# Two gated cross-attention and feed-forward layers over a batch

A Trainium2 kernel in raw Bass, and a series of changes to it. Each change is traced through the code, then its result is given.

Five engine queues run an attention phase and then a row-wise phase, both software-pipelined over the batch index. In the attention phase each `body` of the Tensor, Vector and Scalar queues has steps `u` from 0 to 23, and one body works on several neighbouring batches at once. The Tensor queue issues scores, `attend` calls and named jobs that share the PSUM tensors `misc` and `aux`; `s_full` and `s_free` count each job as filled and as copied out. Operands for the scores are split into three bf16 parts and stacked by DMA into `q6` and `k6`. Semaphores with per-batch counts order the engines and the DMAs, and two-slot buffers alternate with the parity `par` and `opp`.

## The inputs

The reference program's inputs, by name, type and shape:

~~~text
x: float32 [32, 256, 256]
ctx_2048: float32 [32, 120, 512]
mask_BxS2_if0: int32 [32, 120]
g_xattn: float32 [2]
g_ffn: float32 [2]
L0_xattn_w_qkv: float32 [768, 256]
L0_xattn_w_proj: float32 [256, 256]
L0_xattn_b_proj: float32 [256]
L0_ffn_weight: float32 [256, 256]
L0_ffn_bias: float32 [256]
L1_xattn_W_in: float32 [256, 256]
L1_xattn_b_in: float32 [256]
L1_xattn_g_res: float32 [256]
L1_xattn_g_init: float32 [512]
L1_ffn_rhs: float32 [256, 256]
~~~

## The kernel

This version passes the check below. Parts that the changes do not touch are left out, as marked.

~~~python
import math
from contextlib import ExitStack
import concourse.bass as bass
from concourse import mybir
F32 = mybir.dt.float32
BF16 = mybir.dt.bfloat16
I32 = mybir.dt.int32
ALU = mybir.AluOpType
ACT = mybir.ActivationFunctionType
AX = mybir.AxisListType
def flamingo_two_layers(
    nc: bass.Bass,
    x: bass.AP,
    ctx_2048: bass.AP,
    patch_lens: bass.AP,
    g_xattn: bass.AP,
    g_ffn: bass.AP,
    w_qkv: bass.AP,
    w_proj: bass.AP,
    b_proj: bass.AP,
    w_ternary: bass.AP,
    b_ternary: bass.AP,
# ... lines 23 to 28 left out
):
    NB, S, C = x.shape
    NP, CC = ctx_2048.shape[1:]
    P = 128
    T = S // P
    KT = C // P
    H = 16
    D = C // H
    HU = H // 2
    KEYS = S + NP
    KEYP = 3 * P
    NKT = KEYP // P
    FC = S + KEYS
    SLOTS = 6
    KR = SLOTS * D
    KM = KR + 3
    VW = 32
    HG = 4
    NG = H // HG
    HS = NG * NKT * 2
    SR = 3
    PR = 8
    assert HS % SR == 0 and HS % PR == 0 and H * T % HS == 8
    SCALE = D ** -0.5
    LN_EPS = 1e-5
    RMS_EPS = 1e-5
    ROUND = 1.5 * 2.0 ** 23
    DT = -math.log(-math.expm1(-0.001))
    BCOEF = math.exp(-0.001)
    assert (S, C, T, KT) == (256, 256, 2, 2) and NP <= P and CC == 2 * C
    Q_PART = [0, 0, 1, 1, 0, 2]
    K_PART = [0, 1, 0, 1, 2, 0]
    powers_dram = nc.dram_tensor("powers", (NB, NP, S), F32, kind="Internal").ap()
    input_dram = nc.dram_tensor("recurrence_input", (NB, NP, C), F32, kind="Internal").ap()
    x_rows = x.rearrange("b (t p) c -> b p t c", p=P)
    out_rows = out.rearrange("b (t p) c -> b p t c", p=P)
    with ExitStack() as ctx:
        def sb(name, shape, dt=F32):
            return ctx.enter_context(nc.sbuf_tensor(name, shape, dt))
        def ps(name, shape, dt=F32):
            return ctx.enter_context(nc.psum_tensor(name, shape, dt))
        def sem(name):
            return ctx.enter_context(nc.semaphore(name))
# ... lines 72 to 147 left out
        KON = 4 * HU * KEYP // 2
        ONES_PAIR = 1.0 + 0x3F80 * 2.0 ** -23
        def again(lo, n, shape):
            return stage[:, lo:lo + n].rearrange(shape, t=T, c=C)
# ... lines 152 to 239 left out
        def wait(e, semaphore, value):
            if not isinstance(value, int) or value > 0:
                e.wait_ge(semaphore, value)
        def own_wait(e, semaphore, value):
            e.wait_ge(semaphore, value)
            e.sem_inc(s_waits)
        def live(b):
            return not isinstance(b, int) or 0 <= b < NB
        JOBS = {
            "xT": (0, 0, 1, 2), "q": (0, 2, 4, 2), "proj": (0, 8, 4, -1), "k": (0, 13, 4, 2), "v": (0, 18, 4, 1),
            "ends": (1, 2, 1, 1), "o3": (1, 4, 1, -1), "aT": (1, 6, 1, -1), "neg1": (1, 8, 1, 0), "o0": (1, 10, 1, 0),
            "kcT": (1, 14, 1, 2), "o1": (1, 16, 1, 0), "neg0": (1, 20, 1, 1), "o2": (1, 22, 1, 0),
        }
        FIRST, LAST = -3, NB
        LOOP0, LOOP1 = 2, NB - 6
        def job_no(b, name):
            bank, at = JOBS[name][:2]
            mine = [(u, off) for m, u, _, off in JOBS.values() if m == bank]
            if isinstance(b, int):
                n = sum(live(i + off) for i in range(FIRST, b) for _, off in mine)
                return n + sum(live(b + off) for u, off in mine if u < at)
            return (b - LOOP0) * len(mine) + job_no(LOOP0, name)
        def wait_full(e, b, name):
            e.wait_ge(s_full[JOBS[name][0]], job_no(b, name) + 1)
        def wait_taken(e, b, name):
            e.wait_ge(s_free[JOBS[name][0]], job_no(b, name) + 1)
        def own_wait_full(e, b, name):
            own_wait(e, s_full[JOBS[name][0]], job_no(b, name) + 1)
        def own_wait_taken(e, b, name):
            own_wait(e, s_free[JOBS[name][0]], job_no(b, name) + 1)
        def maxima_of(u):
            for j in range(H * T * u // HS, H * T * (u + 1) // HS):
                yield (0, 12 + j // T, j % T) if j < 4 * T else (1, j // T - 4, j % T)
        def iterations(e, body, setup={}):
            for b in range(FIRST, LOOP0):
                body(b // 2, b % 2)
                if b in setup:
                    setup[b]()
            with e.Fori(LOOP0 // 2, LOOP1 // 2) as i:
                body(i, 0)
                body(i, 1)
            for b in range(LOOP1, LAST + 1):
                body(b // 2, b % 2)
        N_CONST = 21
        N_EARLY = 17
        N_W0 = 6
        N_W = 9
        STACK = 2 * SLOTS * 16
        block = ctx.enter_context(nc.Block())
        def sync_attention(sp):
# ... lines 290 to 314 left out
            def stack(B, par, m):
                r = 2 * par + m
                U = B * 2 + m
                wait(sp, s_st, (U - 3) * (HS // 2))
                for part, steps in ((0, 1), (1, 3), (2, 4)):
                    sp.wait_ge(s_split, U * 4 + steps)
                    for slot in range(SLOTS):
                        rows = slice(slot * D, slot * D + D)
                        if Q_PART[slot] == part:
                            sp.dma_start(q6[rows, r, :, :], parts[:, m, part, 0:S]).then_inc(d_stack[r], 16)
                        if K_PART[slot] == part:
                            sp.dma_start(k6[rows, r, :, 0:KEYS], parts[:, m, part, S:FC]).then_inc(d_stack[r], 16)
            def body(i, par):
                b, opp = i * 2 + par, 1 - par
                if live(b + 5):
                    sp.wait_ge(s_stat0, (b + 4) * 4)
                    sp.dma_start(xs[:, b + 5, :, :], x_rows[b + 5]).then_inc(d_x[opp], 16)
                if live(b + 1):
                    own_wait(sp, s_plug, (b + 1) * 5 + 5)
                    sp.dma_start(powers_dram[b + 1], gath[0:NP, opp, :]).then_inc(d_dep[opp], 16)
                    own_wait(sp, s_u, (b + 1) * 4 + 4)
                    sp.dma_start(input_dram[b + 1], u_in[0:NP, opp, :]).then_inc(d_dep[opp], 16)
                if live(b + 2):
                    stack(b + 2, par, 0)
                if live(b + 3) and live(b + 1):
                    own_wait(sp, s_vcx, b + 2)
                    sp.wait_ge(s_u, (b + 1) * 4 + 3)
                    sp.dma_start(cx[0:NP, opp, :], ctx_2048[b + 3]).then_inc(d_cx[opp], 16)
                if live(b + 2):
                    stack(b + 2, par, 1)
            iterations(sp, body)
        def pool_attention(pool):
            pool.memset(ident[:, :], 0.0).then_inc(s_const, 1)
            pool.memset(identb[:, :], 0.0).then_inc(s_const, 1)
            pool.wait_ge(s_const, 2)
            for m in (ident, identb):
                pool.affine_select(out=m[:, :], in_=m[:, :], compare_op=ALU.not_equal, fill=1.0, base=0,
                                   pattern=[[-1, P]], channel_multiplier=1).then_inc(s_const, 1)
            pool.memset(ones[:, :], 1.0).then_inc(s_const, 1)
            pool.memset(ones2[:, :], 1.0).then_inc(s_const, 1)
            pool.memset(onesb[:, :], 1.0).then_inc(s_const, 1)
            for c, value in enumerate((128.0 - ROUND, -ROUND, -128.0)):
                pool.memset(cst[:, c:c + 1], value).then_inc(s_const, 1)
            pool.memset(mv23[:, :, :, :], 1.0).then_inc(s_const, 1)
            pool.memset(gath[:, :, :], 1.0).then_inc(s_const, 1)
            pool.memset(mhalf[:, :], -0.5).then_inc(s_const, 1)
            pool.iota(iota_i[:, :], pattern=[[1, S]], base=0, channel_multiplier=0).then_inc(s_const, 1)
            pool.iota(iota_pi[:, :], pattern=[[0, 1]], base=0, channel_multiplier=1).then_inc(s_const, 1)
            pool.wait_ge(s_const, 15)
            pool.tensor_copy(iota_s[:, :], iota_i[:, :]).then_inc(s_const, 1)
            pool.tensor_copy(iota_p[:, :], iota_pi[:, :]).then_inc(s_const, 1)
            pool.memset(k6[0:KR, :, :, KEYS:KEYP], 0.0).then_inc(s_const, 1)
            pool.wait_ge(s_const, 18)
            pool.memset(k6_ones[:, KON // 2:], ONES_PAIR).then_inc(s_const, 1)
            pool.wait_ge(s_const, 19)
            pool.memset(v[:, :, :, :, D:VW], 0.0).then_inc(s_const, 1)
            pool.wait_ge(s_const, 20)
            pool.memset(v[:, :, :, :, D:D + 1], 1.0).then_inc(s_const, 1)
            pool.wait_ge(s_set_v, 3)
            def body(i, par):
                b, opp = i * 2 + par, 1 - par
                if live(b + 1):
                    B = b + 1
                    c = B * 4
                    own_wait(pool, s_csq, B + 1)
                    pool.tensor_scalar(csq[0:NP, 1:2], csq[0:NP, 0:1], 1.0 / CC, RMS_EPS, ALU.mult, ALU.add).then_inc(s_u, 1)
                    pool.wait_ge(s_u, c + 1)
                    pool.tensor_tensor(csq[0:NP, 2:3], csq[0:NP, 1:2], mhalf[0:NP, 0:1], ALU.pow).then_inc(s_u, 1)
                    own_wait(pool, s_u, c + 2)
                    if live(b - 1):
                        own_wait(pool, d_dep[opp], (i + (par - 1) // 2) * 32 + 32)
                    pool.tensor_scalar(u_in[0:NP, opp, :], cx[0:NP, opp, 0:C], 0.0, csq[0:NP, 2:3], ALU.add, ALU.mult).then_inc(s_u, 1)
                    pool.wait_ge(s_u, c + 3)
                    pool.tensor_tensor(u_in[0:NP, opp, :], u_in[0:NP, opp, :], ginit[0:NP, :], ALU.mult).then_inc(s_u, 1)
                if live(b + 3):
                    B = b + 3
                    own_wait(pool, s_stat0, (B + 1) * 4)
                    pool.tensor_scalar(rn0[:, 0, :], mv0[:, :, 1], 1.0, LN_EPS, ALU.mult, ALU.add).then_inc(s_rn0, 1)
                    pool.wait_ge(s_rn0, B * 3 + 1)
                    if live(B - 1):
# ... lines 395 to 399 left out
                    for t in range(T):
                        pool.tensor_tensor(xs[:, B, t, :], xs[:, B, t, :], bias_p[:, :], ALU.add).then_inc(s_xb, 1)
                if live(b - 1):
                    own_wait(pool, s_x1, (b - 1) * 7 + 4)
                    pool.tensor_scalar(rs[:, :], mvt[:, :, 1], 1.0, LN_EPS, ALU.mult, ALU.add).then_inc(s_std, 1)
                    own_wait(pool, s_std, (b - 1) * 2 + 1)
                    pool.tensor_tensor(rs1[:, bass.ds((b - 1) * T, T)], rs[:, :], mhalf[:, 0:T], ALU.pow).then_inc(s_std, 1)
                if live(b + 2):
                    for m in range(2):
# ... lines 409 to 413 left out
                        if live(b + 1):
                            own_wait(pool, d_stack[2 * opp + m], (i + (par + 1) // 2) * STACK + STACK)
                        pool.tensor_scalar(parts[:, m, 0, :], f, 1.0, 0.0, ALU.mult, ALU.add).then_inc(s_split, 1)
                        own_wait(pool, s_split, c + 1)
                        pool.tensor_tensor(f, f, parts[:, m, 0, :], ALU.subtract).then_inc(s_split, 1)
                        own_wait(pool, s_split, c + 2)
                        pool.tensor_scalar(parts[:, m, 1, :], f, 1.0, 0.0, ALU.mult, ALU.add).then_inc(s_split, 1)
                        own_wait(pool, s_split, c + 3)
                        pool.tensor_tensor(parts[:, m, 2, :], f, parts[:, m, 1, :], ALU.subtract).then_inc(s_split, 1)
            iterations(pool, body)
        def tensor_attention(pe):
# ... lines 425 to 457 left out
            def body(i, par):
                b, opp = i * 2 + par, 1 - par
                def scores_t(u):
                    g, k, pair = u // (2 * NKT), u // 2 % NKT, u % 2
                    r = 2 * par + 2 * u // HS
                    if u % (HS // 2) == 0:
                        pe.wait_ge(d_neg[r], i * 16 + 16)
                    wait(pe, s_exp, b * HS + u - SR + 1)
                    for j in range(2):
                        h = (g * HG + pair * 2 + j) % HU
                        mm = pe.matmul(st_ps[u % SR][:, j * S:(j + 1) * S], k6[0:KM, r, h, k * P:(k + 1) * P],
                                       q6[0:KM, r, h, :], start=True, stop=True)
                    mm.then_inc(s_st, 1)
                def scores(B, pB, iB, h, t):
                    r = 2 * pB + h // HU
                    if h % HU == 0 and t == 0:
                        pe.wait_ge(d_stack[r], iB * STACK + STACK)
                    wait(pe, s_red, (B * H + h) * T + t - 1)
                    pe.matmul(ms_ps[t][:, 0:KEYS], q6[0:KR, r, h % HU, t * P:(t + 1) * P],
                              k6[0:KR, r, h % HU, 0:KEYS], start=True, stop=True).then_inc(s_ms, 1)
                def attend(B, pB, w):
                    g, k = w // NKT, w % NKT
                    pe.wait_ge(s_exp, B * HS + 2 * w + 2)
                    if k == 0:
                        wait(pe, s_oT, B * NG + g)
                    if w == 0:
                        wait_taken(pe, B - 1, "v")
                    rows = P if k < T else NP
                    for j in range(HG):
                        mm = pe.matmul(pv_ps[VW * j:VW * (j + 1), 0:S], v[0:rows, pB, k, HG * g + j, :],
                                       probs[0:rows, (2 * w + j // 2) % PR, j % 2 * S:(j % 2 + 1) * S],
                                       start=(k == 0), stop=(k == NKT - 1), skip_group_check=True)
                    mm.then_inc(s_pv, 1)
                def make(name, part, off):
                    bank, _, parts_of, _ = JOBS[name]
                    if part == 0:
                        wait(pe, s_free[bank], job_no(b, name))
                    x0, x1 = part // KT, part % KT
                    if name == "xT":
                        pe.wait_ge(s_xn, (b + 3) * 2)
                        for t in range(T):
                            for k in range(KT):
                                mm = pe.transpose(misc[:, k * S + t * P:k * S + (t + 1) * P],
                                                  xn[:, par, t, k * P:(k + 1) * P], ident[:, :])
                    elif name in ("q", "k"):
                        if name == "q" and part == 0:
                            wait_taken(pe, b, "xT")
                            if not live(b + 1):
                                pe.wait_ge(s_set_v, 4)
                        at = (name == "k") * C + x0 * P
                        mm = pe.matmul(misc[:, x0 * S:(x0 + 1) * S], wqkvT[:, x1, at:at + P], xnT[:, par, x1, :],
                                       start=(x1 == 0), stop=(x1 == KT - 1), skip_group_check=True)
                    elif name == "v":
                        mm = pe.matmul(misc[:, x0 * C:(x0 + 1) * C], xnT[:, opp, x1, x0 * P:(x0 + 1) * P],
                                       wqkvT[:, x1, 2 * C:3 * C], start=(x1 == 0), stop=(x1 == KT - 1), skip_group_check=True)
                    elif name == "proj":
                        if part == 0:
                            wait_taken(pe, b, "aT")
                        mm = pe.matmul(misc[:, x0 * C:(x0 + 1) * C], attnT[:, x1, x0 * P:(x0 + 1) * P],
                                       wprojT[:, x1, :], start=(x1 == 0), stop=(x1 == KT - 1), skip_group_check=True)
                    elif name == "kcT":
                        pe.wait_ge(s_cxp, b + 3)
                        for m in range(2):
                            mm = pe.transpose(aux[:, m * P:m * P + NP], cxp[0:NP, m * P:(m + 1) * P], ident[0:NP, 0:NP])
                    elif name in ("neg0", "neg1"):
                        m = int(name[3])
                        pe.wait_ge(s_negc, ((b + off) * 2 + m) * 4 + 4)
                        for t in range(T):
                            mm = pe.transpose(aux[:, :].bitcast(BF16)[0:3 * HU, t * P:(t + 1) * P],
                                              negp[:, m, t, :, :].rearrange("p a h -> p (a h)"), identb[:, :])
                    elif name[0] == "o":
                        g = int(name[1])
                        pe.wait_ge(s_oT, (b + off) * NG + g + 1)
                        for t in range(T):
                            mm = pe.transpose(aux[:, t * P:(t + 1) * P], oT[:, t * P:(t + 1) * P], ident[:, :])
                    elif name == "aT":
                        wait_taken(pe, b, "o3")
                        for t in range(T):
                            for k in range(KT):
                                mm = pe.transpose(aux[:, k * S + t * P:k * S + (t + 1) * P],
                                                  attn[:, t, k * P:(k + 1) * P], ident[:, :])
                    elif name == "ends":
                        pe.wait_ge(s_hot, b + 2)
                        mm = pe.matmul(aux[0:NP, 0:S], onesb[0:NP, 0:NP], hot[0:NP, :], start=True, stop=True)
                    if part == parts_of - 1:
                        mm.then_inc(s_full[bank], 1)
                def all_scores(which):
                    for nxt, h, t in which:
                        if nxt and live(b + 1):
                            scores(b + 1, opp, i + (par + 1) // 2, h, t)
                        elif not nxt and live(b):
                            scores(b, par, i, h, t)
                for u in range(HS):
                    first, *others = maxima_of(u)
                    if live(b):
                        scores_t(u)
                    all_scores([first])
                    if u == 1 and live(b - 1):
                        attend(b - 1, opp, NG * NKT - 1)
                    elif u % 2 and u > 1 and live(b):
                        attend(b, par, (u - 3) // 2)
                    for name, (_, at, n, off) in JOBS.items():
                        if at <= u < at + n and live(b + off):
                            make(name, u - at, off)
                    all_scores(others)
            iterations(pe, body, {-2: setup})
        def vector_attention(dve):
            dve.memset(k6_ones[:, 0:KON // 2], ONES_PAIR).then_inc(s_k6, 1)
            dve.wait_ge(d_w0, N_W0 * 16)
            dve.wait_ge(s_const, N_EARLY)
            dve.wait_ge(s_set_a, 1)
            for vec, gate in ((bias_p, 0), (bias_0, 2)):
                dve.tensor_scalar(vec[:, :], vec[:, :], tg[:, gate:gate + 1], None, ALU.mult).then_inc(s_set_v, 1)
            dve.tensor_scalar(ginit[:, :], ginit[:, :], BCOEF, None, ALU.mult).then_inc(s_set_v, 1)
            def weights_qkv():
                dve.wait_ge(s_set_pe, 1)
                for k in range(KT):
                    for a in range(4):
                        dve.tensor_copy(wqkvT[:, k, a * P:(a + 1) * P].rearrange("p (d h) -> p d h", h=HU),
                                        st_ps[k][:, a * P:(a + 1) * P].rearrange("p (h d) -> p d h", d=D))
                    ins = dve.tensor_copy(wqkvT[:, k, 2 * C:], st_ps[2][:, k * C:(k + 1) * C])
                ins.then_inc(s_set_v, 1)
            def setup():
                dve.wait_ge(d_w, N_W * 16)
                dve.tensor_copy(lens[:, :], lens_i[:, :]).then_inc(s_set_v, 1)
                dve.wait_ge(s_set_v, 5)
                dve.tensor_tensor_scan(ends[:, :], ones[0:NB, 0:NP], lens[:, :], -1.0, ALU.mult, ALU.add).then_inc(s_set_v, 1)
                dve.wait_ge(s_set_v, 6)
                dve.tensor_scalar(lens[:, :], ends[:, :], 0.0, float(S), ALU.is_lt, ALU.mult).then_inc(s_set_v, 1)
                dve.wait_ge(s_set_v, 7)
                dve.tensor_tensor(ends[:, :], ends[:, :], lens[:, :], ALU.add).then_inc(s_set_v, 1)
                dve.wait_ge(s_set_pe, 3)
                dve.tensor_copy(wprojT[:, :, :], ms_ps[0][:, :].rearrange("p (k c) -> p k c", c=C)).then_inc(s_set_v, 1)
# ... lines 591 to 594 left out
                dve.tensor_copy(endsT[0:NP, :], st_ps[0][0:NP, 0:NB]).then_inc(s_set_v, 1)
                dve.tensor_reduce(small[:, 0:1], st_w0, AX.XY, ALU.add, apply_absolute_value=True).then_inc(s_set_v, 1)
                dve.wait_ge(s_set_pe, 4)
                w1t = pv_ps[:, :].rearrange("p (k c) -> p k c", c=C)
# ... lines 599 to 614 left out
                dve.wait_ge(s_set_v, 20)
                dve.tensor_scalar(st_in, st_in, -127.0, ROUND, ALU.max, ALU.add).then_inc(s_set_v, 1)
                dve.wait_ge(s_set_v, 21)
                dve.tensor_scalar(w1b, st_in, -ROUND, None, ALU.add).then_inc(s_set_v, 1)
                dve.tensor_scalar(st_proj, st_w0, small[:, 6:7], None, ALU.is_gt).then_inc(s_set_v, 1)
                dve.tensor_scalar(st_w0, st_w0, small[:, 7:8], None, ALU.is_lt).then_inc(s_set_v, 1)
# ... lines 621 to 627 left out
            def body(i, par):
                b, opp = i * 2 + par, 1 - par
                def maximum(B, h, t):
                    m = h // HU
                    if h % HU == 0 and t == 0 and live(B - 1):
                        dve.wait_ge(s_negc, ((B - 1) * 2 + m) * 4 + 4)
                    dve.wait_ge(s_ms, (B * H + h) * T + t + 1)
                    dve.tensor_reduce(neg[:, m, t, h % HU:h % HU + 1], ms_ps[t][:, 0:KEYS], AX.X, ALU.max,
                                      negate=True).then_inc(s_red, 1)
# ... lines 637 to 649 left out
                def normalise(B, g):
                    wait_full(dve, b, f"o{g}")
                    o4 = aux[:, 0:T * P].rearrange("p (t j c) -> p t j c", t=T, c=VW)
                    dve.reciprocal(rcp[:, :, :], o4[:, :, :, D]).then_inc(s_rcp, 1)
                    dve.wait_ge(s_rcp, B * NG + g + 1)
                    dve.tensor_tensor(attn[:, :, g * HG * D:(g + 1) * HG * D].rearrange("p t (j d) -> p t j d", d=D),
                                      o4[:, :, :, 0:D], rcp[:, :, :].unsqueeze(3).broadcast_to([P, T, HG, D]),
                                      ALU.mult).then_inc(s_free[1], 1)
                def maxima(which):
                    for nxt, h, t in which:
                        if nxt and live(b + 1):
                            maximum(b + 1, h, t)
                        elif not nxt and live(b):
                            maximum(b, h, t)
                for u in range(HS):
                    first, *others = maxima_of(u)
                    maxima([first])
                    if u == 1 and live(b + 3):
                        dve.wait_ge(d_x[opp], (i + (par + 3) // 2) * 16 + 16)
                        if live(b + 2):
                            own_wait(dve, s_rn0, (b + 3) * 3)
                        for t in range(T):
                            dve.bn_stats(bn[:, t, :], xs[:, b + 3, t, :]).then_inc(s_stat0, 1)
                    if u == 2 and live(b + 3):
                        own_wait(dve, s_stat0, (b + 3) * 4 + 2)
                        for t in range(T):
                            dve.bn_aggr(mv0[:, t, :], bn[:, t, :]).then_inc(s_stat0, 1)
                    if u == 5 and live(b - 1):
                        normalise(b - 1, 3)
                    if u in (11, 17, 23) and live(b):
# ... lines 680 to 683 left out
                        split_neg(b + 1, 0)
                    if u == 12 and live(b - 1):
                        wait_full(dve, b, "proj")
                        dve.wait_ge(s_xb, b * 2)
                        dve.scalar_tensor_tensor(xs[:, b - 1, :, :], misc[:, :].rearrange("p (t c) -> p t c", c=C), tg[:, 0:1],
                                                 xs[:, b - 1, :, :], ALU.mult, ALU.add).then_inc(s_free[0], 1)
                    if u == 13 and live(b - 1):
                        own_wait_taken(dve, b, "proj")
                        for t in range(T):
                            dve.bn_stats(bn1[:, t, :], xs[:, b - 1, t, :]).then_inc(s_x1, 1)
                    if u == 15 and live(b - 1):
                        own_wait(dve, s_x1, (b - 1) * 7 + 2)
                        if live(b - 2):
                            own_wait(dve, s_std, (b - 1) * 2)
                        for t in range(T):
                            dve.bn_aggr(mvt[:, t, :], bn1[:, t, :]).then_inc(s_x1, 1)
                    if u == 16 and live(b - 1):
                        dve.wait_ge(s_x1, (b - 1) * 7 + 4)
                        dve.tensor_copy(mv1[:, bass.ds((b - 1) * T, T), :], mvt[:, :, :]).then_inc(s_x1, 1)
                        dve.tensor_reduce(mx1[:, bass.ds((b - 1) * T, T)], xs[:, b - 1, :, :], AX.X, ALU.max).then_inc(s_x1, 1)
                    if u == 20 and live(b - 1):
                        dve.tensor_reduce(mn1[:, bass.ds((b - 1) * T, T)], xs[:, b - 1, :, :], AX.X, ALU.min).then_inc(s_x1, 1)
                    if u == 0 and live(b + 1):
                        if live(b):
                            wait_full(dve, b - 1, "ends")
                        dve.tensor_scalar(hot[0:NP, :], iota_s[0:NP, :], endsT[0:NP, bass.ds(b + 1, 1)], None,
                                          ALU.is_equal).then_inc(s_hot, 1)
                    c = (b + 1) * 5
                    if u == 3 and live(b + 1):
                        wait_full(dve, b, "ends")
                        dve.tensor_scalar(plug[0:NP, 0, :], aux[0:NP, 0:S], 1.0, None, ALU.min).then_inc(s_free[1], 1)
                    if u == 4 and live(b + 1):
                        wait_taken(dve, b, "ends")
                        dve.tensor_tensor_scan(plug[0:NP, 1, :], ones2[0:NP, :], plug[0:NP, 0, :], -1.0, ALU.mult, ALU.add).then_inc(s_plug, 1)
                    if u == 7 and live(b + 1):
                        dve.wait_ge(s_plug, c + 1)
                        dve.tensor_scalar(plug[0:NP, 2, :], plug[0:NP, 1, :], 0.0, float(NP - 1), ALU.max, ALU.min).then_inc(s_plug, 1)
                    if u == 8 and live(b + 1):
                        dve.wait_ge(s_plug, c + 2)
                        if live(b):
                            dve.wait_ge(s_decay, b + 1)
                        dve.tensor_scalar(plug[0:NP, 3, :], plug[0:NP, 2, :], iota_p[0:NP, :], 0.0, ALU.subtract, ALU.max).then_inc(s_plug, 1)
                    if u == 9 and live(b + 1):
                        if live(b - 1):
                            dve.wait_ge(d_dep[opp], (i + (par - 1) // 2) * 32 + 32)
                        dve.tensor_scalar(gath[0:NP, opp, :], plug[0:NP, 2, :], iota_p[0:NP, :], None, ALU.is_ge).then_inc(s_plug, 1)
                    if u == 10 and live(b + 1):
                        dve.wait_ge(s_plug, c + 4)
                        dve.wait_ge(s_decay, b + 2)
                        dve.tensor_tensor(gath[0:NP, opp, :], gath[0:NP, opp, :], plug[0:NP, 1, :], ALU.mult).then_inc(s_plug, 1)
                    maxima(others)
            iterations(dve, body, {-3: weights_qkv, -2: setup})
        def scalar_attention(act):
            act.wait_ge(d_w0, N_W0 * 16)
            act.activation(tg[:, :], gates[:, :], ACT.Tanh).then_inc(s_set_a, 1)
            def setup():
                act.wait_ge(s_set_v, 27)
            def body(i, par):
                b, opp = i * 2 + par, 1 - par
                def exp(u):
                    act.wait_ge(s_st, b * HS + u + 1)
                    wait(act, s_pv, b * (HS // 2) + (u - PR) // 2 + 1)
                    act.activation(probs[:, u % PR, :], st_ps[u % SR][:, :], ACT.Exp).then_inc(s_exp, 1)
                def neg_rows(B, pB, m, waits):
                    wait_full(act, b, f"neg{m}")
                    if waits:
                        act.wait_ge(d_neg[2 * par + 1 - m], i * 16 + 16)
                    act.copy(negT[:, :], aux[:, :].bitcast(BF16)[0:3 * HU, 0:S]).then_inc(s_free[1], 1)
                    own_wait_taken(act, b, f"neg{m}")
                    act.dma_start(q6[KR:KM, 2 * pB + m, :, :], negT[:, :]).then_inc(d_neg[2 * pB + m], 16)
                def copy_o(B, g):
                    act.wait_ge(s_pv, (B * NG + g + 1) * NKT)
                    if not (isinstance(b, int) and B * NG + g == 0):
                        wait_full(act, b - (g == 3), f"o{(g - 1) % NG}")
                    act.copy(oT[:, :], pv_ps[:, 0:S]).then_inc(s_oT, 1)
                for u in range(HS):
                    if u == 1 and live(b + 2):
                        wait_full(act, b, "xT")
                        act.copy(xnT[:, par, :, :], misc[:, :].rearrange("p (k r) -> p k r", r=S)).then_inc(s_free[0], 1)
                    if u == 2 and live(b - 1):
# ... lines 764 to 766 left out
                    if u == 4 and live(b + 1):
                        act.wait_ge(d_cx[opp], (i + (par + 1) // 2) * 16 + 16)
                        if live(b):
                            act.wait_ge(s_u, b * 4 + 1)
                        act.activation(cjunk[0:NP, :], cx[0:NP, opp, :], ACT.Square, accum_out=csq[0:NP, 0:1]).then_inc(s_csq, 1)
                    if u == 6 and live(b + 2):
# ... lines 773 to 789 left out
                    if u == 12 and live(b + 3):
                        B = b + 3
# ... lines 792 to 794 left out
                        if live(B - 2):
                            wait_full(act, b - 1, "xT")
                        for t in range(T):
                            act.activation(xn[:, opp, t, :], xs[:, B, t, :], ACT.Identity, bias=rn0[:, 3, t:t + 1],
                                           scale=rn0[:, 1, t:t + 1]).then_inc(s_xn, 1)
                    if u == 15 and live(b + 2):
                        wait_full(act, b, "kcT")
                        act.copy(qk[:, :, 2 * S:FC], aux[:, 0:2 * P].rearrange("p (m r) -> p m r", m=2)[:, :, 0:NP]).then_inc(s_free[1], 1)
                    if u == 9 and live(b + 1):
                        act.wait_ge(s_plug, (b + 1) * 5 + 3)
                        act.activation(plug[0:NP, 1, :], plug[0:NP, 3, :], ACT.Exp, scale=-DT).then_inc(s_decay, 1)
                    if u == 17 and live(b + 2):
                        wait_full(act, b, "k")
                        act.copy(qk[:, :, S:2 * S], misc[:, :].rearrange("p (m r) -> p m r", m=2)).then_inc(s_free[0], 1)
                    if u == 21 and live(b + 1):
                        neg_rows(b + 1, opp, 0, live(b))
                    if u == 22 and live(b + 1):
                        wait_full(act, b, "v")
                        if live(b - 1):
                            act.wait_ge(s_pv, b * (HS // 2))
                        act.wait_ge(d_cx[opp], (i + (par + 1) // 2) * 16 + 16)
                        act.copy(v[0:NP, opp, T, :, 0:D], cx[0:NP, opp, C:CC].rearrange("p (h d) -> p h d", d=D)).then_inc(s_vcx, 1)
                        act.wait_ge(s_vcx, b + 2)
                        act.copy(v[:, opp, 0:T, :, 0:D], misc[:, :].rearrange("p (t h d) -> p t h d", t=T, d=D)).then_inc(s_free[0], 1)
                    if live(b):
                        exp(u)
            iterations(act, body, {-2: setup})
        ROUND0, MM0, UPD0, NORM1, MM1, UPD1, NORM3, QUANT, MM2, SCALED, FINAL = 1, 2, 3, 4, 5, 6, 7, 8, 9, 10, 11
        ROW_PEEL = 12
        LOAD = 4
        def row_iterations(e, body):
            for n in range(ROW_PEEL):
                body(n // 2, n % 2)
            with e.Fori(ROW_PEEL // 2, NB // 2) as i:
                body(i, 0)
                body(i, 1)
            for n in range(NB, NB + FINAL):
                body(n // 2, n % 2)
        def half(i, par, off):
            return i + (par - off) // 2, (par - off) % 2
        tq_ps = ms_ps[0][:, :].bitcast(BF16)
        t3_ps = ms_ps[1][:, :].bitcast(BF16)
        def sync_rows(sp):
            for q in d_dep:
                sp.wait_ge(q, NB // 2 * 32)
            def body(i, par):
                n = i * 2 + par
                if live(n - LOAD):
                    B, q = n - LOAD, half(i, par, LOAD)[1]
                    if live(B - 2):
                        own_wait(sp, r_m1, B - 1)
                    sp.dma_start(gath[0:NP, q, :], powers_dram[B]).then_inc(d_in[q], 16)
                    sp.dma_start(u_in[0:NP, q, :], input_dram[B]).then_inc(d_in[q], 16)
                if live(n - FINAL):
                    B, q = n - FINAL, half(i, par, FINAL)[1]
                    sp.wait_ge(r_out, (B + 1) * T)
                    sp.dma_start(out_rows[B], outb[:, q, :, :]).then_inc(d_out[q], 16)
# ... lines 852 to 854 left out
        def pool_rows(pool):
            pool.wait_ge(s_glob, 13)
            def body(i, par):
                n = i * 2 + par
                if live(n - FINAL):
# ... lines 860 to 863 left out
                    for t in range(T):
                        pool.tensor_tensor(outb[:, q, t, :], xs[:, B, t, :], prod[q][:, t, :], ALU.add).then_inc(r_out, 1)
                if live(n - ROUND0):
                    B = n - ROUND0
                    pool.wait_ge(r_y, (B + 1) * T)
                    for t in range(T):
                        pool.tensor_tensor(xs[:, B, t, :], xs[:, B, t, :], bias_0[:, :], ALU.add).then_inc(r_b0, 1)
                    q = half(i, par, ROUND0)[1]
                    pool.tensor_scalar(yq[q], yq[q], ROUND, ROUND + 127.0, ALU.add, ALU.min).then_inc(r_q, 1)
                if live(n - UPD0) or live(n - UPD1):
                    c = (n - UPD0) * 5
                    if live(n - UPD0):
                        own_wait(pool, r_x2, (n - UPD0 + 1) * 5)
                    if live(n - UPD1):
                        own_wait(pool, r_x3, (n - UPD1 + 1) * 5)
                    if live(n - NORM1):
                        own_wait(pool, r_yx, (n - NORM1 + 1) * T)
                    if live(n - NORM3):
                        own_wait(pool, r_y3, (n - NORM3 + 1) * T)
                    pool.tensor_scalar(rn23[:, 2, 0, :], mv23[:, 0, :, 1], 1.0 + RMS_EPS, RMS_EPS * LN_EPS, ALU.mult, ALU.add).then_inc(r_n, 1)
                    pool.tensor_scalar(rn23[:, 2, 1, :], mv23[:, 1, :, 1], 1.0, LN_EPS, ALU.mult, ALU.add).then_inc(r_n, 1)
                    pool.tensor_scalar(rn23[:, 3, :, :], mv23[:, :, :, 0], -1.0, 0.0, ALU.mult, ALU.add).then_inc(r_n, 1)
                    pool.wait_ge(r_n, c + 3)
                    pool.tensor_tensor(rn23[:, 0, :, :], rn23[:, 2, :, :],
# ... lines 888 to 891 left out
        def tensor_rows(pe):
# ... lines 893 to 897 left out
            def body(i, par):
                n = i * 2 + par
                def transposes(bank, rows, identity, done):
                    for t in range(T):
                        for k in range(KT):
                            mm = pe.transpose(bank[:, k * S + t * P:k * S + (t + 1) * P], rows[:, t, k * P:(k + 1) * P], identity[:, :])
                    mm.then_inc(done, 1)
                def product(bank, rowsT, w, done):
                    for t in range(T):
                        for k in range(KT):
                            mm = pe.matmul(bank[:, t * C:(t + 1) * C], rowsT[:, k, t * P:(t + 1) * P], w[:, k, :],
                                           start=(k == 0), stop=(k == KT - 1))
                    mm.then_inc(done, 1)
# ... lines 911 to 937 left out
                if live(n - MM0):
                    B = n - MM0
# ... lines 940 to 949 left out
        def vector_rows(dve):
# ... lines 951 to 971 left out
            def body(i, par):
# ... lines 973 to 982 left out
                if has_0:
# ... lines 984 to 986 left out
                    dve.scalar_tensor_tensor(xs[:, B0, :, :], misc[:, :].rearrange("p (t c) -> p t c", c=C), small[:, 10:11],
                                             xs[:, B0, :, :], ALU.mult, ALU.add).then_inc(r_x2, 1)
                if has_1:
                    B1, q1 = n - UPD1, half(i, par, UPD1)[1]
                    dve.wait_ge(r_m1, B1 + 1)
                    dve.scalar_tensor_tensor(xs[:, B1, :, :], m1_ps[q1][:, :].rearrange("p (t c) -> p t c", c=C), tg[:, 1:2],
                                             xs[:, B1, :, :], ALU.mult, ALU.add).then_inc(r_x3, 1)
                if has_q:
                    Bq, qq_ = n - QUANT, half(i, par, QUANT)[1]
# ... lines 996 to 1012 left out
                if (has_0 or has_1) and (live(n - UPD0 - 1) or live(n - UPD1 - 1)):
                    own_wait(dve, r_n, (n - UPD0) * 5)
                if has_0:
                    own_wait(dve, r_x2, B0 * 5 + 3)
                    for t in range(T):
                        dve.bn_aggr(mv23[:, 0, t, :], bn[:, t, :]).then_inc(r_x2, 1)
                if has_1:
                    own_wait(dve, r_x3, B1 * 5 + 3)
                    for t in range(T):
                        dve.bn_aggr(mv23[:, 1, t, :], bn1[:, t, :]).then_inc(r_x3, 1)
                if has_q:
                    dve.wait_ge(r_q3, cq + 3)
                    for t in range(T):
                        ins = dve.tensor_scalar(y[:, t, :], y[:, t, :], am3[:, 1, t:t + 1], 127.0, ALU.mult, ALU.min)
                    ins.then_inc(r_q3, 1)
                if has_q:
                    dve.wait_ge(r_q3, cq + 4)
                    dve.tensor_scalar(y, y, ROUND, ROUND - 127.0, ALU.add, ALU.max).then_inc(r_q3, 1)
            row_iterations(dve, body)
        def scalar_rows(act):
            act.wait_ge(s_glob, 13)
            def body(i, par):
                n = i * 2 + par
                if live(n - MM0):
                    B, q = n - MM0, half(i, par, MM0)[1]
                    act.wait_ge(r_q, B + 1)
                    if live(B - 2):
                        act.wait_ge(r_tq, B - 1)
                    act.activation(qq[q], yq[q], ACT.Relu, bias=cst[:, 0:1]).then_inc(r_s, 1)
                if live(n - MM2):
                    B, q = n - MM2, half(i, par, MM2)[1]
# ... lines 1044 to 1047 left out
                if live(n - MM1):
                    B = n - MM1
                    act.wait_ge(r_tx, B + 1)
                    wait(act, r_m1, B)
                    act.copy(yxT, pv_ps[:, 0:KT * S].rearrange("p (k r) -> p k r", k=KT)).then_inc(r_cx, 1)
                if live(n - MM0):
                    B = n - MM0
# ... lines 1055 to 1058 left out
                if live(n - MM2):
                    B = n - MM2
# ... lines 1061 to 1088 left out
        def _(sp):
            sync_attention(sp)
            sync_rows(sp)
        @block.gpsimd
        def _(pool):
            pool_attention(pool)
            pool_rows(pool)
        @block.tensor
        def _(pe):
            tensor_attention(pe)
            tensor_rows(pe)
        @block.vector
        def _(dve):
            vector_attention(dve)
            vector_rows(dve)
        @block.scalar
        def _(act):
            scalar_attention(act)
            scalar_rows(act)
_INS = ["x", "ctx_2048", "mask_BxS2_if0", "g_xattn", "g_ffn", "L0_xattn_w_qkv", "L0_xattn_w_proj", "L0_xattn_b_proj",
        "L0_ffn_weight", "L0_ffn_bias", "L1_xattn_W_in", "L1_xattn_b_in", "L1_xattn_g_res", "L1_xattn_g_init",
        "L1_ffn_rhs"]
def kernel(**inputs):
# ... lines 1112 to 1116 left out
    for name in _INS:
        a = np.ascontiguousarray(inputs[name])
        arrays[f"in_{name}"] = a
        args.append(nc.dram_tensor(f"in_{name}", a.shape, mybir.dt.from_np(a.dtype), kind="ExternalInput").ap())
    shape = inputs["x"].shape
    args.append(nc.dram_tensor("out_dram", shape, F32, kind="ExternalOutput").ap())
# ... lines 1123 to 1125 left out
~~~

## The check

Each version is built for the chip and then run in the instruction-level simulator with its race detector on. The run must end, and the outputs must be finite and agree with the reference within bounds. A version can fail by a data race (a PSUM bank conflict among them), a semaphore race, a deadlock, NaN or inf, wrong values, a read of memory that it has not written, or a refusal by the build. The simulator fills memory that was never written with NaN and refuses most reads of bytes that still belong to an earlier tile.

## Change 1, to the kernel above

~~~diff
--- before.py
+++ after.py
@@ -246,7 +246,7 @@
         def live(b):
             return not isinstance(b, int) or 0 <= b < NB
         JOBS = {
-            "xT": (0, 0, 1, 2), "q": (0, 2, 4, 2), "proj": (0, 8, 4, -1), "k": (0, 13, 4, 2), "v": (0, 18, 4, 1),
+            "xT": (0, 0, 1, 2), "q": (0, 2, 4, 2), "proj": (0, 8, 4, -1), "k": (0, 14, 4, 2), "v": (0, 19, 4, 1),
             "ends": (1, 2, 1, 1), "o3": (1, 4, 1, -1), "aT": (1, 6, 1, -1), "neg1": (1, 8, 1, 0), "o0": (1, 10, 1, 0),
             "kcT": (1, 14, 1, 2), "o1": (1, 16, 1, 0), "neg0": (1, 20, 1, 1), "o2": (1, 22, 1, 0),
         }
@@ -803,17 +803,18 @@
                     if u == 9 and live(b + 1):
                         act.wait_ge(s_plug, (b + 1) * 5 + 3)
                         act.activation(plug[0:NP, 1, :], plug[0:NP, 3, :], ACT.Exp, scale=-DT).then_inc(s_decay, 1)
-                    if u == 17 and live(b + 2):
+                    if u == 18 and live(b + 2):
                         wait_full(act, b, "k")
                         act.copy(qk[:, :, S:2 * S], misc[:, :].rearrange("p (m r) -> p m r", m=2)).then_inc(s_free[0], 1)
                     if u == 21 and live(b + 1):
                         neg_rows(b + 1, opp, 0, live(b))
-                    if u == 22 and live(b + 1):
-                        wait_full(act, b, "v")
+                    if u == 19 and live(b + 1):
                         if live(b - 1):
                             act.wait_ge(s_pv, b * (HS // 2))
                         act.wait_ge(d_cx[opp], (i + (par + 1) // 2) * 16 + 16)
                         act.copy(v[0:NP, opp, T, :, 0:D], cx[0:NP, opp, C:CC].rearrange("p (h d) -> p h d", d=D)).then_inc(s_vcx, 1)
+                    if u == 23 and live(b + 1):
+                        wait_full(act, b, "v")
                         act.wait_ge(s_vcx, b + 2)
                         act.copy(v[:, opp, 0:T, :, 0:D], misc[:, :].rearrange("p (t h d) -> p t h d", t=T, d=D)).then_inc(s_free[0], 1)
                     if live(b):
@@ -868,8 +869,6 @@
                     pool.wait_ge(r_y, (B + 1) * T)
                     for t in range(T):
                         pool.tensor_tensor(xs[:, B, t, :], xs[:, B, t, :], bias_0[:, :], ALU.add).then_inc(r_b0, 1)
-                    q = half(i, par, ROUND0)[1]
-                    pool.tensor_scalar(yq[q], yq[q], ROUND, ROUND + 127.0, ALU.add, ALU.min).then_inc(r_q, 1)
                 if live(n - UPD0) or live(n - UPD1):
                     c = (n - UPD0) * 5
                     if live(n - UPD0):
@@ -1016,6 +1015,10 @@
                     own_wait(dve, r_x2, B0 * 5 + 3)
                     for t in range(T):
                         dve.bn_aggr(mv23[:, 0, t, :], bn[:, t, :]).then_inc(r_x2, 1)
+                if live(n - ROUND0):
+                    B, q = n - ROUND0, half(i, par, ROUND0)[1]
+                    dve.wait_ge(r_y, (B + 1) * T)
+                    dve.tensor_scalar(yq[q], yq[q], ROUND, ROUND + 127.0, ALU.add, ALU.min).then_inc(r_q, 1)
                 if has_1:
                     own_wait(dve, r_x3, B1 * 5 + 3)
                     for t in range(T):
~~~

The `k` and `v` jobs and their copies move later, the `cx` part of `v` is copied separately at `u == 19`, and the rounding of `yq` moves from `pool_rows` to `vector_rows`. Two things are to be checked: whether each `misc` job is copied out before the next overwrites it, without a circular wait, and whether `r_y` and `r_q` order the rounding between the writer and reader of `yq[q]`.

`k` now fills `misc` at steps 14 to 17 and `v` at 19 to 22; the order in bank 0 stays, so `job_no` returns the same numbers. Part 0 of a job waits on `s_free[0]`: `k` for DVE's `proj` step at `u == 12`, `v` for the Scalar copy at `u == 18`, the next `xT` for the copy at `u == 23`. The copy at 18 stands behind `exp(17)`, which needs `scores_t(17)` and `attend` through `w = 4`, issued at step 11. The copy at 23 stands behind `exp(22)`, which needs `w = 7`, issued at step 17. All these producers are earlier Tensor steps, so no circle closes. The `cx` part at 19 takes its `s_pv` and `d_cx` waits along, ahead of the other copy.

On DVE the rounding waits for `r_y` at `(B + 1) * T`, the value Pool used, then raises `r_q` once per batch. `act.wait_ge(r_q, B + 1)` precedes the Relu that reads `yq[q]`. With `ROUND0` 1 and `MM0` 2, the rounding is issued one iteration before its reader.

Verdict: it passes the check.

Result: the version passed the check.

## Change 2, on top of change 1

~~~diff
--- before.py
+++ after.py
@@ -268,7 +268,8 @@
         def own_wait_taken(e, b, name):
             own_wait(e, s_free[JOBS[name][0]], job_no(b, name) + 1)
         def maxima_of(u):
-            for j in range(H * T * u // HS, H * T * (u + 1) // HS):
+            counts = [1, 2, 1, 2, 1, 1] * NG
+            for j in range(sum(counts[:u]), sum(counts[:u + 1])):
                 yield (0, 12 + j // T, j % T) if j < 4 * T else (1, j // T - 4, j % T)
         def iterations(e, body, setup={}):
             for b in range(FIRST, LOOP0):
@@ -552,13 +553,13 @@
                     if live(b):
                         scores_t(u)
                     all_scores([first])
+                    for name, (_, at, n, off) in JOBS.items():
+                        if at <= u < at + n and live(b + off):
+                            make(name, u - at, off)
                     if u == 1 and live(b - 1):
                         attend(b - 1, opp, NG * NKT - 1)
                     elif u % 2 and u > 1 and live(b):
                         attend(b, par, (u - 3) // 2)
-                    for name, (_, at, n, off) in JOBS.items():
-                        if at <= u < at + n and live(b + off):
-                            make(name, u - at, off)
                     all_scores(others)
             iterations(pe, body, {-2: setup})
         def vector_attention(dve):
@@ -664,13 +665,13 @@
                 for u in range(HS):
                     first, *others = maxima_of(u)
                     maxima([first])
-                    if u == 1 and live(b + 3):
+                    if u == 2 and live(b + 3):
                         dve.wait_ge(d_x[opp], (i + (par + 3) // 2) * 16 + 16)
                         if live(b + 2):
                             own_wait(dve, s_rn0, (b + 3) * 3)
                         for t in range(T):
                             dve.bn_stats(bn[:, t, :], xs[:, b + 3, t, :]).then_inc(s_stat0, 1)
-                    if u == 2 and live(b + 3):
+                    if u == 4 and live(b + 3):
                         own_wait(dve, s_stat0, (b + 3) * 4 + 2)
                         for t in range(T):
                             dve.bn_aggr(mv0[:, t, :], bn[:, t, :]).then_inc(s_stat0, 1)
@@ -687,21 +688,21 @@
                         dve.wait_ge(s_xb, b * 2)
                         dve.scalar_tensor_tensor(xs[:, b - 1, :, :], misc[:, :].rearrange("p (t c) -> p t c", c=C), tg[:, 0:1],
                                                  xs[:, b - 1, :, :], ALU.mult, ALU.add).then_inc(s_free[0], 1)
-                    if u == 13 and live(b - 1):
+                    if u == 14 and live(b - 1):
                         own_wait_taken(dve, b, "proj")
                         for t in range(T):
                             dve.bn_stats(bn1[:, t, :], xs[:, b - 1, t, :]).then_inc(s_x1, 1)
-                    if u == 15 and live(b - 1):
+                    if u == 16 and live(b - 1):
                         own_wait(dve, s_x1, (b - 1) * 7 + 2)
                         if live(b - 2):
                             own_wait(dve, s_std, (b - 1) * 2)
                         for t in range(T):
                             dve.bn_aggr(mvt[:, t, :], bn1[:, t, :]).then_inc(s_x1, 1)
-                    if u == 16 and live(b - 1):
+                    if u == 20 and live(b - 1):
                         dve.wait_ge(s_x1, (b - 1) * 7 + 4)
                         dve.tensor_copy(mv1[:, bass.ds((b - 1) * T, T), :], mvt[:, :, :]).then_inc(s_x1, 1)
                         dve.tensor_reduce(mx1[:, bass.ds((b - 1) * T, T)], xs[:, b - 1, :, :], AX.X, ALU.max).then_inc(s_x1, 1)
-                    if u == 20 and live(b - 1):
+                    if u == 22 and live(b - 1):
                         dve.tensor_reduce(mn1[:, bass.ds((b - 1) * T, T)], xs[:, b - 1, :, :], AX.X, ALU.min).then_inc(s_x1, 1)
                     if u == 0 and live(b + 1):
                         if live(b):
@@ -715,19 +716,19 @@
                     if u == 4 and live(b + 1):
                         wait_taken(dve, b, "ends")
                         dve.tensor_tensor_scan(plug[0:NP, 1, :], ones2[0:NP, :], plug[0:NP, 0, :], -1.0, ALU.mult, ALU.add).then_inc(s_plug, 1)
-                    if u == 7 and live(b + 1):
+                    if u == 8 and live(b + 1):
                         dve.wait_ge(s_plug, c + 1)
                         dve.tensor_scalar(plug[0:NP, 2, :], plug[0:NP, 1, :], 0.0, float(NP - 1), ALU.max, ALU.min).then_inc(s_plug, 1)
-                    if u == 8 and live(b + 1):
+                    if u == 9 and live(b + 1):
                         dve.wait_ge(s_plug, c + 2)
                         if live(b):
                             dve.wait_ge(s_decay, b + 1)
                         dve.tensor_scalar(plug[0:NP, 3, :], plug[0:NP, 2, :], iota_p[0:NP, :], 0.0, ALU.subtract, ALU.max).then_inc(s_plug, 1)
-                    if u == 9 and live(b + 1):
+                    if u == 10 and live(b + 1):
                         if live(b - 1):
                             dve.wait_ge(d_dep[opp], (i + (par - 1) // 2) * 32 + 32)
                         dve.tensor_scalar(gath[0:NP, opp, :], plug[0:NP, 2, :], iota_p[0:NP, :], None, ALU.is_ge).then_inc(s_plug, 1)
-                    if u == 10 and live(b + 1):
+                    if u == 15 and live(b + 1):
                         dve.wait_ge(s_plug, c + 4)
                         dve.wait_ge(s_decay, b + 2)
                         dve.tensor_tensor(gath[0:NP, opp, :], gath[0:NP, opp, :], plug[0:NP, 1, :], ALU.mult).then_inc(s_plug, 1)
@@ -800,7 +801,7 @@
                     if u == 15 and live(b + 2):
                         wait_full(act, b, "kcT")
                         act.copy(qk[:, :, 2 * S:FC], aux[:, 0:2 * P].rearrange("p (m r) -> p m r", m=2)[:, :, 0:NP]).then_inc(s_free[1], 1)
-                    if u == 9 and live(b + 1):
+                    if u == 11 and live(b + 1):
                         act.wait_ge(s_plug, (b + 1) * 5 + 3)
                         act.activation(plug[0:NP, 1, :], plug[0:NP, 3, :], ACT.Exp, scale=-DT).then_inc(s_decay, 1)
                     if u == 18 and live(b + 2):
~~~

The score maxima get a new distribution over the steps, `make` runs before `attend` on the tensor queue, and several vector and scalar steps move to later values of `u`. Two things are to be checked: whether every wait inside `make` can be met without the `attend` now issued after it, and whether `s_plug` and `s_decay` still order all reads and writes of `plug` and `gath`.

`attend` is issued at odd `u` only, with `w = (u - 3) // 2` after step 1. Jobs wait only in part 0, and the one job that starts at an odd step is `v`, at 19. Its wait is for the `k` copy at Scalar step 18. That copy needs the last part of `k`, issued at 17, and follows `exp(17)`, which needs `scores_t(17)` and `s_pv` at `b * 12 + 5`: `attend` through `w = 4`, issued at 11. The `w = 8` call now behind `make` is not among them. The new `counts` sum to 32, `H * T`, keep the order of the maxima and put each at the same step as before or an earlier one, and Tensor and Vector both take them from `maxima_of`.

Row 1 of `plug` is scanned at 4 (`c + 1`) and row 2 made at 8 (`c + 2`). Row 3 is made at 9 (`c + 3`), after `s_decay` at `b + 1`, the previous batch's Exp that read row 3. The Exp at 11 overwrites row 1 only after `c + 3`, hence after row 2 has been made from it. `gath` gets its `is_ge` at 10 (`c + 4`), after the slot's `d_dep`. The multiply at 15 waits for `c + 4` and for `s_decay` at `b + 2`, so both its inputs have landed.

Verdict: it passes the check.

Result: the version passed the check.

## Change 3, on top of change 1

~~~diff
--- before.py
+++ after.py
@@ -337,7 +337,7 @@
                 if live(b + 2):
                     stack(b + 2, par, 0)
                 if live(b + 3) and live(b + 1):
-                    own_wait(sp, s_vcx, b + 2)
+                    sp.wait_ge(s_vcx, b + 2)
                     sp.wait_ge(s_u, (b + 1) * 4 + 3)
                     sp.dma_start(cx[0:NP, opp, :], ctx_2048[b + 3]).then_inc(d_cx[opp], 16)
                 if live(b + 2):
@@ -356,16 +356,16 @@
             for c, value in enumerate((128.0 - ROUND, -ROUND, -128.0)):
                 pool.memset(cst[:, c:c + 1], value).then_inc(s_const, 1)
             pool.memset(mv23[:, :, :, :], 1.0).then_inc(s_const, 1)
-            pool.memset(gath[:, :, :], 1.0).then_inc(s_const, 1)
+            pool.memset(gath[:, :], 1.0).then_inc(s_const, 1)
             pool.memset(mhalf[:, :], -0.5).then_inc(s_const, 1)
             pool.iota(iota_i[:, :], pattern=[[1, S]], base=0, channel_multiplier=0).then_inc(s_const, 1)
             pool.iota(iota_pi[:, :], pattern=[[0, 1]], base=0, channel_multiplier=1).then_inc(s_const, 1)
             pool.wait_ge(s_const, 15)
             pool.tensor_copy(iota_s[:, :], iota_i[:, :]).then_inc(s_const, 1)
             pool.tensor_copy(iota_p[:, :], iota_pi[:, :]).then_inc(s_const, 1)
-            pool.memset(k6[0:KR, :, :, KEYS:KEYP], 0.0).then_inc(s_const, 1)
+            pool.memset(k6[:, :, :, KEYS:KEYP], 0.0).then_inc(s_const, 1)
             pool.wait_ge(s_const, 18)
-            pool.memset(k6_ones[:, KON // 2:], ONES_PAIR).then_inc(s_const, 1)
+            pool.memset(k6[KR:KM, :, :, :], 1.0).then_inc(s_const, 1)
             pool.wait_ge(s_const, 19)
             pool.memset(v[:, :, :, :, D:VW], 0.0).then_inc(s_const, 1)
             pool.wait_ge(s_const, 20)
~~~

The `s_vcx` wait in `sync_attention` becomes a plain `wait_ge`, and the pool memsets of `gath` and `k6` are written with other index ranges, the ones rows directly through `k6[KR:KM, :, :, :]`. Two things are to be checked: whether `gath[:, :]` covers the whole buffer, and whether any bytes of `k6` written by both these memsets and the vector memset of `k6_ones` are written in a synchronised order.

`gath[0:NP, opp, :]` shows three dimensions, and an omitted last index takes all of it, so `gath[:, :]` still fills the buffer and adds one to `s_const`. The `s_vcx` wait keeps its value and guards the load of `cx`.

`KON` is 4 * 8 * 384 // 2 = 6144 fp32 words, one partition of `k6` in bf16 pairs, and `k6_ones`, whose definition is left out, stands for rows `KR:KM`, 96 to 98, which the diff names in its place. DVE's first instruction writes words 0 to 3071, the first two of four entries, and raises `s_k6`. In the version it starts from, Pool zeroed `k6[0:KR, ...]` and set words from 3072 on: disjoint bytes. Now `k6[:, :, :, KEYS:KEYP]` reaches rows 96 to 98 in all four entries. Ahead of it stand only waits on `s_const`, at 2 and 15, which count Pool's own work. Two queues write the same bytes unordered.

The memset of `k6[KR:KM, :, :, :]` overlaps DVE's half too, but comes later, behind `s_const` at 18. On a chip every order ends in ones; the race detector still refuses the pair.

Verdict: it fails with a data race.

Result: the version failed with a data race.

~~~text
RaceCondition: Single-core race (core 0)
WRITE(k6) without proper synchronization with prior op WRITE(k6) which is DVE instruction #1, but this WRITE is only synchronized with DVE instructions through #0.
Prior Instruction I-5854 : DVE Memset out=[dt.float32@k6_set+589824:[[6144, 3], [1, 3072]]] mode=Const constant=1065369472  update:S[s_k6]++1
Current Instruction I-774 :  PL Memset out=[dt.bfloat16@k6_set+376:[[12288, 128], [384, 32], [1, 8]]] mode=Const constant=0  update:S[s_const]++1
~~~

## Change 4, on top of change 2

~~~diff
--- before.py
+++ after.py
@@ -671,7 +671,7 @@
                             own_wait(dve, s_rn0, (b + 3) * 3)
                         for t in range(T):
                             dve.bn_stats(bn[:, t, :], xs[:, b + 3, t, :]).then_inc(s_stat0, 1)
-                    if u == 4 and live(b + 3):
+                    if u == 2 and live(b + 3):
                         own_wait(dve, s_stat0, (b + 3) * 4 + 2)
                         for t in range(T):
                             dve.bn_aggr(mv0[:, t, :], bn[:, t, :]).then_inc(s_stat0, 1)
@@ -688,17 +688,17 @@
                         dve.wait_ge(s_xb, b * 2)
                         dve.scalar_tensor_tensor(xs[:, b - 1, :, :], misc[:, :].rearrange("p (t c) -> p t c", c=C), tg[:, 0:1],
                                                  xs[:, b - 1, :, :], ALU.mult, ALU.add).then_inc(s_free[0], 1)
-                    if u == 14 and live(b - 1):
+                    if u == 13 and live(b - 1):
                         own_wait_taken(dve, b, "proj")
                         for t in range(T):
                             dve.bn_stats(bn1[:, t, :], xs[:, b - 1, t, :]).then_inc(s_x1, 1)
-                    if u == 16 and live(b - 1):
+                    if u == 15 and live(b - 1):
                         own_wait(dve, s_x1, (b - 1) * 7 + 2)
                         if live(b - 2):
                             own_wait(dve, s_std, (b - 1) * 2)
                         for t in range(T):
                             dve.bn_aggr(mvt[:, t, :], bn1[:, t, :]).then_inc(s_x1, 1)
-                    if u == 20 and live(b - 1):
+                    if u == 16 and live(b - 1):
                         dve.wait_ge(s_x1, (b - 1) * 7 + 4)
                         dve.tensor_copy(mv1[:, bass.ds((b - 1) * T, T), :], mvt[:, :, :]).then_inc(s_x1, 1)
                         dve.tensor_reduce(mx1[:, bass.ds((b - 1) * T, T)], xs[:, b - 1, :, :], AX.X, ALU.max).then_inc(s_x1, 1)
~~~

Four vector steps move to earlier values of `u`: the `bn_aggr` into `mv0`, the `bn_stats` into `bn1`, the `bn_aggr` into `mvt`, and the step writing `mv1` and `mx1`. Two things are to be checked: whether the `s_stat0` wait at `u == 2` follows the `bn_stats` that satisfy it, and whether the `s_x1` thresholds still match the order of its increments.

At step 2 two blocks now run in source order: `bn_stats` on `xs[:, b + 3, t, :]`, which raises `s_stat0` twice, then the block with `own_wait(dve, s_stat0, (b + 3) * 4 + 2)`. A batch gives four increments, two from `bn_stats` and two from `bn_aggr`, so that value is the `b + 3` earlier batches plus both `bn_stats`. These are already on DVE's queue ahead of the wait, so it is met, and `bn` has landed before `bn_aggr` reads it.

`s_x1` takes seven increments per batch: two `bn_stats` at 13, two `bn_aggr` at 15, the copy into `mv1` and the maximum into `mx1` at 16, the minimum into `mn1` at 22. At 13, `own_wait_taken(dve, b, "proj")` holds the reads until the step-12 update of `xs` is complete. `bn_aggr` waits for `(b - 1) * 7 + 2`, both statistics; the copy waits for `(b - 1) * 7 + 4`, both aggregates, as Pool does. Before `mvt` is rewritten, `s_std` at `(b - 1) * 2` shows that Pool is done with batch `b - 2`. Every threshold meets its increments in order.

Verdict: it passes the check.

Result: the version passed the check.
